# One-hot comparisons against the lane number on the vector engine: SBUF scalar with an accumulator output instead of a PSUM broadcast operand

A Trainium2 kernel in raw Bass, reviewed for correctness before it was run.

## The reference

~~~python
import numpy as np
import jax
import jax.numpy as jnp
def _softmax(x, axis=-1):
    return jax.nn.softmax(x, axis=axis)
def _gelu(x):
    return jax.nn.gelu(x, approximate=True)
def _silu(x):
    return jax.nn.silu(x)
def _sigmoid(x):
    return jax.nn.sigmoid(x)
def _layernorm(x, axis=-1, eps=1e-05):
    m = jnp.mean(x, axis=axis, keepdims=True)
    v = jnp.var(x, axis=axis, keepdims=True)
    return (x - m) / jnp.sqrt(v + eps)
def _scatter_add(tgt, idx, src, axis=0):
    return tgt.at[idx].add(src)
def _segment_sum(src, seg, n):
    return jax.ops.segment_sum(src, seg, n)
kernel_name = 'mk_gnn_resnorm_d4_gnn_r8_b88964'
def setup_inputs(seed: int=0):
    np.random.seed(seed)
    _w = jnp.asarray
    def _rec_inputs():
        import jax
        import jax.numpy as jnp
        _gk = jax.random.key(seed)
        x = -0.0001006 + 1 * jax.random.normal(jax.random.fold_in(_gk, 1), (12500, 48), jnp.float32)
        _s = jax.random.randint(jax.random.fold_in(_gk, 2), (100000,), 0, 12500, jnp.int32)
        _d = jax.random.randint(jax.random.fold_in(_gk, 3), (100000,), 0, 12500, jnp.int32)
        _loop = jnp.arange(12500, dtype=jnp.int32)
        src = jnp.concatenate([_s, _d, _loop])
        dst = jnp.concatenate([_d, _s, _loop])
        _o = jnp.argsort(dst, stable=True)
        src = src[_o]
        dst = dst[_o]
        edge_attr_48 = -4.21973e-05 + 0.999841 * jax.random.normal(jax.random.fold_in(_gk, 12), (212500, 48), jnp.float32)
        edge_weight = jax.random.uniform(jax.random.fold_in(_gk, 14), (212500,), jnp.float32, 0.0, 0.999998)
        return (x, src, dst, edge_attr_48, edge_weight)
    x, src, dst, edge_attr_48, edge_weight = _rec_inputs()
    def _L0_gnn_setup():
        import jax, jax.numpy as jnp
        import numpy as np
        N_NODES = 12500
        N_EDGES = 200000
        D_FEAT = 48
        key = jax.random.key(seed)
        k1, k2, k3, k4 = jax.random.split(key, 4)
        node_feat = jax.random.normal(k1, (N_NODES, D_FEAT), dtype=jnp.float32)
        edge_feat = jax.random.normal(k2, (N_EDGES, D_FEAT), dtype=jnp.float32)
        src = jax.random.randint(k3, (N_EDGES,), 0, N_NODES, dtype=jnp.int32)
        dst = jax.random.randint(k4, (N_EDGES,), 0, N_NODES, dtype=jnp.int32)
        eps = jnp.zeros((1,), dtype=jnp.float32)
        return {'node_feat': node_feat, 'edge_feat': edge_feat, 'src': src, 'dst': dst, 'eps': eps}
    _L0_gnn_all = _L0_gnn_setup()
    _L0_gnn_in = {k: v for k, v in _L0_gnn_all.items() if k in ('eps',)}
    del _L0_gnn_all
    def _L1_gnn_setup():
        import jax, jax.numpy as jnp
        import numpy as np
        N_NODES = 12500
        N_EDGES = 200000
        D_FEAT = 48
        N_LAYERS = 2
        key = jax.random.key(seed)
        k1, k2, k3 = jax.random.split(key, 3)
        row = jax.random.randint(k1, (N_EDGES,), 0, N_NODES, dtype=jnp.int32)
        col = jax.random.randint(k2, (N_EDGES,), 0, N_NODES, dtype=jnp.int32)
        x = jax.random.normal(k3, (N_NODES, D_FEAT), dtype=jnp.float32)
        return {'row': row, 'col': col, 'x': x}
    _L1_gnn_all = _L1_gnn_setup()
    _L1_gnn_in = {k: v for k, v in _L1_gnn_all.items() if k in ()}
    del _L1_gnn_all
    def _L2_gnn_setup():
        import jax, jax.numpy as jnp
        import numpy as np
        N_NODES = 12500
        N_EDGES = 200000
        D_IN = 48
        D_H = 48
        D_OUT = 48
        def _graph_conv(x, src, dst, w_rel, w_root, b, num_nodes):
            agg = jax.ops.segment_sum(x[src], dst, num_segments=num_nodes)
            return agg @ w_rel + x @ w_root + b
        key = jax.random.key(seed)
        ks = jax.random.split(key, 8)
        s = 0.05
        x = jax.random.normal(ks[0], (N_NODES, D_IN), dtype=jnp.float32)
        edge_index = jax.random.randint(ks[1], (2, N_EDGES), 0, N_NODES, dtype=jnp.int64)
        w_rel1 = jax.random.normal(ks[2], (D_IN, D_H), dtype=jnp.float32) * s
        w_root1 = jax.random.normal(ks[3], (D_IN, D_H), dtype=jnp.float32) * s
        b1 = jax.random.normal(ks[4], (D_H,), dtype=jnp.float32) * s
        w_rel2 = jax.random.normal(ks[5], (D_H, D_OUT), dtype=jnp.float32) * s
        w_root2 = jax.random.normal(ks[6], (D_H, D_OUT), dtype=jnp.float32) * s
        b2 = jax.random.normal(ks[7], (D_OUT,), dtype=jnp.float32) * s
        return {'x': x, 'edge_index': edge_index, 'w_rel1': w_rel1, 'w_root1': w_root1, 'b1': b1, 'w_rel2': w_rel2, 'w_root2': w_root2, 'b2': b2}
    _L2_gnn_all = _L2_gnn_setup()
    _L2_gnn_in = {k: v for k, v in _L2_gnn_all.items() if k in ('w_rel1', 'w_root1', 'b1', 'w_rel2', 'w_root2', 'b2')}
    del _L2_gnn_all
    def _L3_gnn_setup():
        import jax, jax.numpy as jnp
        import numpy as np
        N_NODES = 12500
        N_EDGES = 200000
        D_IN = 48
        D_OUT = 48
        key = jax.random.key(seed)
        k1, k2, k3, k4, k5 = jax.random.split(key, 5)
        x = jax.random.normal(k1, (N_NODES, D_IN), dtype=jnp.float32)
        init_range = np.sqrt(6.0 / (D_IN + D_OUT)).astype(np.float32)
        w = jax.random.uniform(k2, (D_IN, D_OUT), dtype=jnp.float32, minval=-init_range, maxval=init_range)
        b = jnp.zeros((D_OUT,), dtype=jnp.float32)
        edge_src = jax.random.randint(k3, (N_EDGES,), 0, N_NODES, dtype=jnp.int32)
        edge_dst = jax.random.randint(k4, (N_EDGES,), 0, N_NODES, dtype=jnp.int32)
        adj_vals = jax.random.uniform(k5, (N_EDGES,), dtype=jnp.float32)
        return {'x': x, 'w': w, 'b': b, 'edge_src': edge_src, 'edge_dst': edge_dst, 'adj_vals': adj_vals}
    _L3_gnn_all = _L3_gnn_setup()
    _L3_gnn_in = {k: v for k, v in _L3_gnn_all.items() if k in ('w', 'b')}
    del _L3_gnn_all
    return {'x': x, 'src': src, 'dst': dst, 'edge_attr_48': edge_attr_48, 'edge_weight': edge_weight, 'L0_gnn_eps': _L0_gnn_in['eps'], 'L2_gnn_w_rel1': _L2_gnn_in['w_rel1'], 'L2_gnn_w_root1': _L2_gnn_in['w_root1'], 'L2_gnn_b1': _L2_gnn_in['b1'], 'L2_gnn_w_rel2': _L2_gnn_in['w_rel2'], 'L2_gnn_w_root2': _L2_gnn_in['w_root2'], 'L2_gnn_b2': _L2_gnn_in['b2'], 'L3_gnn_w': _L3_gnn_in['w'], 'L3_gnn_b': _L3_gnn_in['b']}
def reference(x, src, dst, edge_attr_48, edge_weight, L0_gnn_eps, L2_gnn_w_rel1, L2_gnn_w_root1, L2_gnn_b1, L2_gnn_w_rel2, L2_gnn_w_root2, L2_gnn_b2, L3_gnn_w, L3_gnn_b):
    import jax
    import jax.numpy as jnp
    def _L0_gnn_ref(node_feat, edge_feat, src, dst, eps):
        import jax, jax.numpy as jnp
        import numpy as np
        N_NODES = 12500
        N_EDGES = 200000
        D_FEAT = 48
        m = jax.nn.relu(node_feat[src] + edge_feat)
        neigh = jax.ops.segment_sum(m, dst, num_segments=N_NODES)
        return (1.0 + eps[0]) * node_feat + neigh
    def _L1_gnn_ref(row, col, x):
        import jax, jax.numpy as jnp
        import numpy as np
        N_NODES = 12500
        N_EDGES = 200000
        D_FEAT = 48
        N_LAYERS = 2
        n = x.shape[0]
        loop = jnp.arange(n, dtype=row.dtype)
        r = jnp.concatenate([row, loop])
        c = jnp.concatenate([col, loop])
        deg = jax.ops.segment_sum(jnp.ones(r.shape, dtype=x.dtype), r, num_segments=n)
        dinv = jnp.where(deg > 0, jax.lax.rsqrt(deg), 0.0)
        w = dinv[r] * dinv[c]
        for _ in range(N_LAYERS):
            x = jax.ops.segment_sum(w[:, None] * x[c], r, num_segments=n)
        return x
    def _L2_gnn_ref(x, edge_index, w_rel1, w_root1, b1, w_rel2, w_root2, b2):
        import jax, jax.numpy as jnp
        import numpy as np
        N_NODES = 12500
        N_EDGES = 200000
        D_IN = 48
        D_H = 48
        D_OUT = 48
        def _graph_conv(x, src, dst, w_rel, w_root, b, num_nodes):
            agg = jax.ops.segment_sum(x[src], dst, num_segments=num_nodes)
            return agg @ w_rel + x @ w_root + b
        src, dst = (edge_index[0], edge_index[1])
        n = x.shape[0]
        h = jax.nn.relu(_graph_conv(x, src, dst, w_rel1, w_root1, b1, n))
        out = _graph_conv(h, src, dst, w_rel2, w_root2, b2, n)
        return out
    def _L3_gnn_ref(x, w, b, edge_src, edge_dst, adj_vals):
        import jax, jax.numpy as jnp
        import numpy as np
        N_NODES = 12500
        N_EDGES = 200000
        D_IN = 48
        D_OUT = 48
        xw = jnp.matmul(x, w)
        msgs = adj_vals[:, None] * xw[edge_src]
        agg = jax.ops.segment_sum(msgs, edge_dst, num_segments=N_NODES)
        return jax.nn.relu(agg + b)
    edge_index = jnp.stack([src, dst])
    x = _layernorm(x + _L0_gnn_ref(x, edge_attr_48, src, dst, L0_gnn_eps), axis=-1)
    x = _layernorm(x + _L1_gnn_ref(src, dst, x), axis=-1)
    x = _layernorm(x + _L2_gnn_ref(x, edge_index, L2_gnn_w_rel1, L2_gnn_w_root1, L2_gnn_b1, L2_gnn_w_rel2, L2_gnn_w_root2, L2_gnn_b2), axis=-1)
    x = _layernorm(x + _L3_gnn_ref(x, L3_gnn_w, L3_gnn_b, src, dst, edge_weight), axis=-1)
    return x
_drawn_inputs = setup_inputs
def setup_inputs(seed=0):
    import zlib
    import numpy as np
    out = dict(_drawn_inputs(seed))
    spreads = {'L3_gnn_b': (0.0, 0.731)}
    factors = {'L2_gnn_b2': 3.458}
    for name, (base, spread) in spreads.items():
        noise = np.random.default_rng([zlib.crc32(name.encode()), seed]).standard_normal(out[name].shape)
        drawn = base * np.exp(spread * noise) if base else spread * noise
        out[name] = jnp.asarray(drawn.astype(out[name].dtype))
    for name, factor in factors.items():
        out[name] = (out[name] * factor).astype(out[name].dtype)
    return out
~~~

## The kernel before

This version passed the check below.

Parts that the change does not touch are left out, as marked.

~~~python
import concourse.bass as bass
from concourse import mybir
from contextlib import ExitStack
F32 = mybir.dt.float32
BF16 = mybir.dt.bfloat16
I32 = mybir.dt.int32
U8 = mybir.dt.uint8
ALU = mybir.AluOpType
ACT = mybir.ActivationFunctionType
AX = mybir.AxisListType
N, E, D = 12500, 212500, 48
P = 128
NB = 98
NBX = NB + 1
FULL = N // NB
REST = N - FULL * NB
EFULL = E // P
ETAIL = E - EFULL * P
K = 8
T = 128
GB = 5
RING = 2 * GB
UNITS_MOST = (E + (K - 1) * NB * NB) // K
BATCHES = RING * -(-((UNITS_MOST + (T - 1) * NB) // T) // RING)
U = BATCHES * T
ROW = D + 4
META = 3
NOBODY = 255
RC = 4
RS = 4
RB = 2 * RS
EC = RC * RB * -(-(EFULL + 1) // (RC * RB))
CC = 16
CI = 8
QB = 7
LAG = 4
BLOCKS = 30
EPS = 1e-5
W3 = 3 * D
WHOLE = 12582912.0
DST, SRC = 0, 1
PASSES = [(DST, "edge"), (SRC, "plain"), (SRC, "plain"), (DST, "plain"), (DST, "plain"), (DST, "weight")]
# ... lines 43 to 52 left out
def gnn_program(nc, x_in, src_in, dst_in, ea_in, w_in, eps_in, w_rel1, w_root1, b1, w_rel2, w_root2, b2,
# ... lines 54 to 56 left out
    with ExitStack() as ctx:
        def sb(name, shape, dt=F32):
            return ctx.enter_context(nc.sbuf_tensor(name, shape, dt))
        def sem(name):
            return ctx.enter_context(nc.semaphore(name))
        DUMMIES = P * RC
        rows_dram = nc.dram_tensor("edge_rows", (U * K + DUMMIES, ROW), F32).ap()
        meta_dram = nc.dram_tensor("unit_rows", (2 * U, META), I32).ap()
        shift_dram = nc.dram_tensor("cell_shift", (NB, NB), F32).ap()
        block_dram = nc.dram_tensor("blocks_by_edge", (EC, 2, P), BF16).ap()
        part_dram = [nc.dram_tensor(f"parts_by_slot{k}", (BATCHES, T * K), U8).ap() for k in range(2)]
        unit_dram = nc.dram_tensor("messages_in_parts", (2 * U, K * W3), BF16).ap()
        ones = sb("ones", [128, 128])
        before = sb("before", [128, 128])
        ident = sb("ident", [128, 128])
        ident_b = sb("ident_b", [128, 128], BF16)
        later = sb("later", [128, 128], BF16)
        lane_c = sb("lane_c", [128, NBX * CI], BF16)
        lane_k = sb("lane_k", [128, P * K], BF16)
        lane = sb("lane", [128, NB])
        here = sb("here", [128, 1])
        minus1 = sb("minus1", [128, 1])
        lane_ck = lane_c[:, :].rearrange("p (m c) -> p m c", c=CI)
        lane_mk = lane_k[:, :].rearrange("p (m k) -> p m k", k=K)
        ND = NB * D
        V3_N = NB * W3 // 2
        BIG = sb("BIG", [128, 4 * ND + V3_N])
        X, H, AGG = BIG[:, 0:ND], BIG[:, ND:2 * ND], BIG[:, 2 * ND:3 * ND]
        V3_WORDS = BIG[:, 3 * ND:3 * ND + V3_N]
        V3 = V3_WORDS.bitcast(BF16)
        TMP = BIG[:, 3 * ND + V3_N:4 * ND + V3_N]
        stat = sb("stat", [P, 4, NB])
        dinv = sb("dinv", [P, NB])
        eps_sb = sb("eps_sb", [P, 1])
        weights = sb("weights", [P, 3, D])
        edge = V3_WORDS[:, 0:4 * EC].rearrange("p (c k) -> p c k", k=4)
        field = {"src_part": edge[:, :, 0], "dst_part": edge[:, :, 1], "weight": edge[:, :, 2], "dst_blk": edge[:, :, 3]}
        part = [field["dst_part"], field["src_part"]]
        node_i = [AGG[:, k * EC:(k + 1) * EC].bitcast(I32) for k in range(2)]
        filling = AGG[:, 2 * EC:2 * EC + 2 * K * ROW].rearrange("p (k c) -> p k c", c=ROW)
        w_load, level = H[:, 0:EC], H[:, EC:2 * EC]
        blk = [sb(f"blk{k}", [P, EC], BF16) for k in range(2)]
        pad = sb("pad", [P, EC - EFULL], BF16)
        count = sb("count", [NB, NB])
# ... lines 101 to 103 left out
        first = [sb(f"first{k}", [NB, NB]) for k in range(2)]
        place = sb("place", [NBX, NBX])
        tot_i = sb("tot_i", [NB, 1], I32)
        tot = sb("tot", [NB, 1])
        start = sb("start", [NB, 1])
        batch_no = sb("batch_no", [NB, BATCHES])
        begun = sb("begun", [NB, BATCHES])
        dzero = sb("dzero", [NBX, NBX])
        batch_block = [sb(f"batch_block{k}", [1, BATCHES], I32) for k in range(2)]
        slot_part = [sb(f"slot_part{k}", [128, BATCHES, K], BF16) for k in range(2)]
# ... lines 114 to 127 left out
        WORK_N = 11400
        WORK = sb("WORK", [128, WORK_N])
        used = [0]
        def carve(parts, shape, dt=F32):
# ... lines 132 to 145 left out
            return a
        oh_count = [[carve(P, [CC // CI, NBX, CI], BF16) for _ in range(2)] for _ in range(2)]
        turned = [carve(P, [EC // P, P], BF16) for k in range(2)]
        used[0] = 0
# ... lines 150 to 152 left out
        seen = [carve(P, [RC]) for _ in range(RB)]
        blk_row = [carve(P, [RC, 2, P], BF16) for _ in range(RS)]
        ohT = [carve(NBX, [RC, 2, P], BF16) for _ in range(RS)]
        ohT_f = [carve(NBX, [RC * P]) for _ in range(RS)]
        oh = [[carve(P, [NBX, RC], BF16) for _ in range(RS)] for _ in range(2)]
        picked = TMP[:, 0:RC * NBX].rearrange("p (a b) -> p a b", b=NBX)
        junk = TMP[:, RC * NBX:RC * NBX + RC * P]
        zeros = TMP[:, ND - K * W3:ND]
        used[0] = 0
        hit = [carve(128, [GB, NB]) for _ in range(2)]
        used[0] = 0
        part_u8 = WORK[:, 1024:1024 + -(-BATCHES * K // 128) * 32].bitcast(U8)
        SEL = [carve(128, [T * K], BF16) for _ in range(GB)]
        part_row = [carve(128, [GB, T * K], U8) for _ in range(2)]
        msg = [carve(128, [K, W3], BF16) for _ in range(RING)]
        pair_sum = [carve(P, [2, D]) for _ in range(GB)]
        select = [s.rearrange("p (k u) -> p k u", k=K) for s in SEL]
        onehot = [s.rearrange("p (m k) -> p m k", k=K) for s in SEL]
        z = [H[:, j * K * D:(j + 1) * K * D].rearrange("p (k f) -> p k f", f=D) for j in range(GB)]
        junk_sel = H[:, GB * K * D:GB * K * D + T * K // 2].bitcast(BF16)
        used[0] = GB * T * K // 2 + 2 * GB * T * K // 4
        tT = [carve(P, [QB * P]) for _ in range(2)]
        beside = [carve(P, [QB, 2 * D]) for _ in range(2)]
        used[0] = 0
        turned_degree = [carve(P, [P]) for _ in range(3)]
        turned_begun = [carve(P, [NB]) for _ in range(3)]
        PSUM = ctx.enter_context(nc.psum_tensor("psum", [128, 8 * 512], F32))
        bank = [PSUM[:, k * 512:(k + 1) * 512] for k in range(8)]
        here_p = bank[7][:, 511:512]
        s_edges, s_x, s_small, s_const = sem("edges_loaded"), sem("x_loaded"), sem("small_loaded"), sem("constants_ready")
        s_fill, s_filled, s_split = sem("fill_ready"), sem("dram_filled"), sem("nodes_split")
        s_zeroed = sem("messages_zeroed")
        s_pool_turn, s_sp_turn = sem("gpsimd_turn"), sem("sync_turn")
        s_dve = sem("vector_step")
        s_coh, s_cmm, s_cnt = sem("count_onehots_ready"), sem("count_onehots_used"), sem("cells_counted")
        s_turn, s_turned, s_blkdram = sem("blocks_turned"), sem("turned_copied"), sem("blocks_written")
        s_tab, s_tabmm = sem("table_operand_ready"), sem("table_product_ready")
        s_shift, s_shiftw, s_shiftb = sem("shifts_ready"), sem("shifts_written"), sem("shifts_on_all_lanes")
        s_load = [sem(f"edge_rows_loaded{g}") for g in range(RB)]
        s_blkrow = [sem(f"block_rows_loaded{g}") for g in range(RS)]
        s_roh, s_rf, s_look = sem("rank_onehots_ready"), sem("rank_onehots_widened"), sem("cells_looked_up")
        s_eq, s_rank, s_fin = sem("equal_cells_found"), sem("ranks_summed"), sem("places_moved_on")
        s_meta, s_at = sem("edge_fields_staged"), sem("edge_slots_ready")
        s_scat = [sem(f"edges_scattered{g}") for g in range(RB)]
        s_rows = [sem(f"rows_loaded{s}") for s in range(2)]
        s_took, s_found = sem("slot_fields_taken"), sem("unit_shifts_found")
        s_pturn, s_pcopy, s_pdram = sem("slot_parts_turned"), sem("turned_parts_copied"), sem("slot_parts_written")
        s_target, s_uscat, s_mback, s_mcopied = (sem("unit_targets_ready"), sem("unit_rows_scattered"),
                                                 sem("unit_rows_loaded"), sem("unit_rows_taken"))
        s_value = sem("node_values_ready")
# ... lines 203 to 219 left out
        TURNS = EC // (RC * RB)
        COUNTS = EC // (2 * CC)
        PAIRS = BATCHES // RING
        QUADS = NB // QB
        CHUNKS = [(a, min(a + 128, BATCHES)) for a in range(0, BATCHES, 128)]
# ... lines 225 to 227 left out
        FILLS = BATCHES // RING
        zero_v = unit_dram[0:U, :].rearrange("(i p w u) c -> p i w (u c)", p=128, w=RING // 2, u=2)
        meta_v = meta_dram[0:U, :].rearrange("(p t) c -> p (t c)", p=128)
        PARTS = BATCHES * K
        FULLP, RESTP = PARTS // 128, PARTS % 128
        part_rows = [d.rearrange("t (k p) -> (t k) p", k=K) for d in part_dram]
        ea_c = ea_in[0:EFULL * P, :].rearrange("(p c) f -> p c f", p=P)
        ROOTED = [2 * D, 2 * D, D]
        BIASED = [2 * D, 2 * D, 64]
# ... lines 237 to 240 left out
        def plain_before(q):
            return BATCHES * sum(kind == "plain" for _, kind in PASSES[:q])
        def cut_before(q):
            return BATCHES * q - plain_before(q)
        block = ctx.enter_context(nc.Block())
        @block.sync
        def _(sp):
# ... lines 248 to 257 left out
            sp.dma_start(X[FULL:FULL + 1, 0:REST * D], x_in[FULL * NB:N, :].rearrange("(p b) f -> p (b f)", p=1)).then_inc(s_x, 16)
            for t, (root, rel, b) in enumerate(((w_root1, w_rel1, b1), (w_root2, w_rel2, b2), (w3, None, b3))):
                sp.dma_start(weights[0:D, t, :], root).then_inc(s_small, 16)
                if rel is not None:
                    sp.dma_start(weights[D:2 * D, t, :], rel).then_inc(s_small, 16)
                sp.dma_start(weights[BIASED[t]:BIASED[t] + 1, t, :], b.rearrange("(a n) -> a n", a=1)).then_inc(s_small, 16)
            sp.dma_start(eps_sb[:, :], eps_in.rearrange("(a n) -> a n", a=1).to_broadcast([P, 1])).then_inc(s_small, 16)
            sp.wait_ge(s_turned, 2 * (EC // P))
            for k in range(2):
# ... lines 267 to 270 left out
            def load_columns(i, tail=False):
                for g in range(RB):
                    n = i * RB + g
                    wait_past(sp, s_roh, n - (RS - 1))
                    sp.sem_inc(s_sp_turn, 1)
                    sp.dma_start(blk_row[g % RS].rearrange("p c k m -> p (c k m)"),
                                 block_dram[ds(n * RC, RC), :, :].rearrange("c k m -> (c k m)")
                                 .unsqueeze(0).to_broadcast([P, RC * 2 * P])).then_inc(s_blkrow[g % RS], 16)
                    wait_past(sp, s_scat[g], i * (16 * RC))
                    sp.sem_inc(s_sp_turn, 1)
# ... lines 281 to 286 left out
            sp.wait_ge(s_shiftw, 16)
            sp.dma_start(shift, shift_dram.rearrange("a b -> (a b)").unsqueeze(0).to_broadcast([128, NB * NB])).then_inc(s_shiftb, 16)
            def load_rows(i, s):
                sp.dma_start(rows[s].rearrange("p t k c -> p t (k c)"),
# ... lines 291 to 301 left out
            rounds(sp, PAIRS, load_fields)
            for q, (d, kind) in enumerate(PASSES):
                def load_parts(i, s):
                    sp.dma_start(part_row[s].rearrange("p a b -> p (a b)"),
                                 part_dram[1 - d][ds(i * RING + s * GB, GB), :].rearrange("t n -> (t n)")
                                 .unsqueeze(0).to_broadcast([P, GB * T * K])).then_inc(s_prow[s], 16)
                def load_more(i):
                    for s in range(2):
                        sp.wait_ge(s_sel, i * RING + (s + 1) * GB + q * BATCHES)
                        sp.sem_inc(s_sp_turn, 1)
                        load_parts(i + 1, s)
                        if kind == "edge":
                            sp.wait_ge(s_z, i * RING + (s + 1) * GB)
                            sp.sem_inc(s_sp_turn, 1)
# ... lines 316 to 329 left out
                for s in range(2):
                    load_parts(0, s)
                    if kind == "edge":
                        load_rows(0, s)
                rounds(sp, PAIRS - 1, load_more)
# ... lines 335 to 343 left out
        def _(pool):
            pool.iota(meta_w[:, :, META - 1], [[T, BATCHES]], base=U, channel_multiplier=1).then_inc(s_const, 1)
            pool.iota(lane_ck, [[1, NBX], [0, CI]], base=0, channel_multiplier=0,
                      allow_small_or_imprecise_dtypes=True).then_inc(s_const, 1)
            pool.iota(here[:, :], [[1, 1]], base=0, channel_multiplier=1,
                      allow_small_or_imprecise_dtypes=True).then_inc(s_const, 1)
            pool.memset(ident[:, :], 1.0).then_inc(s_const, 1)
            pool.memset(ident_b[:, :], 1.0).then_inc(s_const, 1)
            pool.wait_ge(s_const, 5)
            for m in (ident, ident_b):
                pool.affine_select(out=m[:, :], in_=m[:, :], compare_op=ALU.is_equal, fill=0.0, base=0,
                                   pattern=[[1, 128]], channel_multiplier=-1).then_inc(s_const, 1)
            pool.memset(ones[:, :], 1.0).then_inc(s_const, 1)
# ... lines 357 to 370 left out
            def scatter_rows(i):
                for g in range(RB):
# ... lines 373 to 377 left out
                    for j in range(RC):
                        pool.indirect_dma_start(
                            rows_dram, bass.IndirectOffsetOnAxis(ap=at_stage[g][:, j:j + 1], axis=0),
                            row_buf[g][:, j, :], None).then_inc(s_scat[g], 16)
            rounds(pool, TURNS, scatter_rows)
            pool.iota(u_here, [[T, BATCHES]], base=0, channel_multiplier=1,
# ... lines 384 to 391 left out
            def scatter_units(t):
                pool.indirect_dma_start(
                    meta_dram, bass.IndirectOffsetOnAxis(ap=target_i[:, t:t + 1], axis=0),
                    meta_w[:, t, :], None).then_inc(s_uscat, 16)
            for q, (d, kind) in enumerate(PASSES):
                if q == 0:
                    pool.wait_ge(s_zeroed, 16 * FILLS)
                for t in range(BATCHES):
# ... lines 400 to 407 left out
                    pool.indirect_dma_start(
                        unit_dram, bass.IndirectOffsetOnAxis(ap=goal[1 - d][:, t:t + 1], axis=0),
                        msg[c].rearrange("p k f -> p (k f)"), None).then_inc(s_store[c], 16)
                if q == 0:
                    pool.wait_ge(s_uscat, 16 * BATCHES)
                    pool.dma_start(unit_meta[:, :], meta_v).then_inc(s_mback, 16)
        @block.scalar
        def _(act):
            act.wait_ge(s_fill, 2)
            act.dma_start(fill_v, filling.rearrange("p k c -> p (k c)").unsqueeze(1)
                          .to_broadcast([128, BATCHES // 2, 2 * K * ROW])).then_inc(s_filled, 16)
            for k in range(2):
                for c in range(EC // P):
# ... lines 421 to 424 left out
            def sum_ranks(i, g):
                n = i * RB + g
                for j in range(RC):
                    act.wait_ge(s_eq, n * RC + (j + 1))
                    wait_past(act, s_rank, n * RC + j)
                    act.activation(junk[:, 0:(j + 1) * P], bank[2 + j % 2][:, 0:(j + 1) * P], ACT.Relu,
                                   bias=minus1[:, :], accum_out=rank[g][:, j:j + 1]).then_inc(s_rank, 1)
            def rank_edges(i):
                for g in range(RB):
                    n = i * RB + g
                    act.wait_ge(s_roh, n + 1)
                    wait_past(act, s_look, n - (RS - 1))
                    act.copy(ohT_f[g % RS].rearrange("p (c m) -> p c m", m=P), ohT[g % RS][:, :, DST, :]).then_inc(s_rf, 1)
                    wait_past(act, s_scat[g], i * (16 * RC))
                    act.copy(row_buf[g][:, :, D:ROW], edge[:, ds(n * RC, RC), :]).then_inc(s_meta, 1)
# ... lines 440 to 444 left out
            def fill_messages(i):
                act.dma_start(zero_v[:, ds(i, 1), :, :].rearrange("p i w c -> p (i w) c"),
                              zeros.bitcast(BF16).unsqueeze(1).to_broadcast([128, RING // 2, 2 * K * W3])).then_inc(s_zeroed, 16)
            def rank_and_fill(i):
                rank_edges(i)
# ... lines 450 to 501 left out
            for q, (d, kind) in enumerate(PASSES):
# ... lines 503 to 514 left out
                def cut_high(i, c):
                    n = i * RING + (c + cut_before(q))
                    act.wait_ge(s_z, n + 1)
                    wait_past(act, s_store[c], i * 16 + 16 * PAIRS * q)
                    act.activation(msg[c][:, :, 0:D], z[c % GB], ACT.Relu if kind == "edge" else ACT.Copy).then_inc(s_high, 1)
                def cut_middle(i, c):
                    n = i * RING + (c + cut_before(q))
                    act.wait_ge(s_rest, n + 1)
                    act.copy(msg[c][:, :, D:2 * D], z[c % GB]).then_inc(s_mid, 1)
                def add_degrees(i, c):
                    t = i * RING + c
                    act.wait_ge(s_sel, t + 1)
                    wait_past(act, s_deg, t)
                    act.activation(junk_sel, SEL[c % GB], ACT.Relu, accum_out=degree[:, ds(t, 1)]).then_inc(s_deg, 1)
                def cut_messages(i):
                    for c in range(RING):
# ... lines 531 to 563 left out
        def _(pe):
# ... lines 565 to 583 left out
            pe.wait_ge(s_const, 16)
            pe.matmul(bank[0][0:NBX, 0:NBX], ident[0:NBX, 0:NBX], dzero[:, :], start=False, stop=True).then_inc(s_cnt, 1)
            tabs = [0]
            def product(out_, a, b, transpose=False):
# ... lines 588 to 598 left out
            def rank_edges(i):
                for g in range(RB):
# ... lines 601 to 610 left out
                    for j in range(RC):
# ... lines 612 to 615 left out
                        pe.matmul(b[:, me], ident_b[:, :], later[:, :], start=False, stop=False)
                        pe.matmul(b[:, upto], ohT[r][:, j, SRC, :], ohT[r][:, 0:j + 1, SRC, :], start=False, stop=True).then_inc(s_eq, 1)
            rounds(pe, TURNS, rank_edges)
            def count_degrees():
# ... lines 620 to 663 left out
            batch_regs = [pe.alloc_register(f"batch_block{k}") for k in range(BLOCKS)]
            for q, (d, kind) in enumerate(PASSES):
                pe.wait_ge(s_value, q + 1)
                if q < 2:
                    pe.wait_ge(s_pcopy, (q + 1) * (-(-PARTS // 512) + 1))
                def select_rows(first_t, n):
                    its_block = load_blocks(pe, batch_regs[0:n], batch_block[1 - d][0:1, ds(first_t, n)])
                    for at in range(n):
                        t, c, b = first_t + at, at % RING, its_block[at]
                        pe.wait_ge(s_sel, t + (1 + q * BATCHES))
                        if kind != "plain":
                            wait_past(pe, s_z, t + (cut_before(q) - (GB - 1)))
                        for k in range(K):
                            if kind == "plain":
                                if k % 3 == 0:
                                    wait_past(pe, s_staged[k // 3], t + (plain_before(q) - 1))
# ... lines 680 to 709 left out
        def _(dve):
# ... lines 711 to 746 left out
            for d in (DST, SRC):
                step(v.tensor_scalar(level, node_i[d], 1.0 / NB, 0.5 / NB - 0.5, ALU.mult, ALU.add))
                step(v.tensor_scalar(level, level, WHOLE, None, ALU.add))
                step(v.tensor_scalar(part[d], level, -WHOLE, None, ALU.add))
                step(v.scalar_tensor_tensor(blk[d][:, :], part[d], -float(NB), node_i[d], ALU.mult, ALU.add))
                step(v.tensor_tensor(blk[d][:, EFULL:EC], blk[d][:, EFULL:EC], pad[:, :], ALU.max))
                v.sem_inc(s_split, 1)
            dve.wait_ge(s_const, 3)
            def equal(out_, lanes, ids):
                return v.tensor_tensor(out_, lanes, ids.unsqueeze(1).to_broadcast(list(out_.shape)), ALU.is_equal)
            def count_onehots(i):
                for s in range(2):
                    wait_past(dve, s_cmm, i * 2 + (s - 1))
                    cols = ds(i * (2 * CC) + s * CC, CC)
                    for k in range(2):
                        m = v.tensor_tensor(oh_count[s][k], lane_ck.unsqueeze(1).to_broadcast([P, CC // CI, NBX, CI]),
                                            blk[k][:, cols].rearrange("p (h c) -> p h c", c=CI).unsqueeze(2)
                                            .to_broadcast([P, CC // CI, NBX, CI]), ALU.is_equal)
                    m.then_inc(s_coh, 1)
            rounds(dve, COUNTS, count_onehots)
# ... lines 767 to 776 left out
            for o in (DST, SRC):
                if o == SRC:
                    product()
                    step(v.tensor_copy(count[:, :], bank[1][0:NB, 0:NB]))
                step(v.tensor_scalar(units_i[:, :], count[:, :], float(K - 1), None, ALU.add))
                step(v.tensor_scalar(units_i[:, :], units_i[:, :], kbits, None, ALU.arith_shift_right))
                step(v.tensor_copy(units[:, :], units_i[:, :]))
                step(v.tensor_tensor_scan(run[:, :], units[:, :], units[:, :], 0.0, ALU.add, ALU.max))
                step(v.tensor_scalar(tot_i[:, :], run[:, NB - 1:NB], float(T - 1), None, ALU.add))
                step(v.tensor_scalar(tot_i[:, :], tot_i[:, :], tbits, None, ALU.arith_shift_right))
                step(v.tensor_copy(tot[:, :], tot_i[:, :]))
                product()
                step(v.tensor_copy(start[:, :], bank[1][0:NB, 128:129]))
                step(v.tensor_tensor(run[:, :], run[:, :], units[:, :], ALU.subtract))
                step(v.tensor_scalar(tot[:, :], start[:, :], float(T), None, ALU.mult))
                step(v.tensor_scalar(first[o][:, :], run[:, :], tot[:, 0:1], None, ALU.add))
                step(v.tensor_scalar(begun[:, :], batch_no[:, :], start[:, 0:1], None, ALU.is_ge))
                product()
                step(v.tensor_scalar(batch_block[o][:, :], bank[7][0:1, 0:BATCHES], -1.0, None, ALU.add))
            product()
            step(v.tensor_scalar(place[0:NB, 0:NB], bank[1][0:NB, 0:NB], float(K), None, ALU.mult))
            product()
            step(v.tensor_tensor(run[:, :], bank[1][0:NB, 0:NB], first[SRC][:, :], ALU.subtract))
            v.engine_nop().then_inc(s_shift, 1)
            dve.wait_ge(s_blkdram, 32)
            def rank_onehots(i, g):
                n = i * RB + g
                dve.wait_ge(s_blkrow[g % RS], i * 32 + (g // RS + 1) * 16)
                wait_past(dve, s_eq, (n - (RS - 1)) * RC)
                v.tensor_tensor(ohT[g % RS].rearrange("p c k m -> p (c k m)"),
                                blk_row[g % RS][0:NBX, :, :, :].rearrange("p c k m -> p (c k m)"),
                                here_p[0:NBX, :].to_broadcast([NBX, RC * 2 * P]), ALU.is_equal)
                for k in range(2):
                    m = equal(oh[k][g % RS], lane_ck[:, :, 0:RC], blk[k][:, ds(n * RC, RC)])
                m.then_inc(s_roh, 1)
            def rank_finish(i, g, mark):
                n = i * RB + g
                dve.wait_ge(s_look, n + 1)
                v.tensor_tensor(place[:, :], place[:, :], bank[0][0:NBX, 0:NBX], ALU.add)
                mark(v.tensor_tensor(picked, bank[1][:, 0:RC * NBX].rearrange("p (a b) -> p a b", b=NBX),
                                     oh[SRC][g % RS].rearrange("p b a -> p a b"), ALU.mult))
                v.sem_inc(s_fin, 1)
                mark(v.tensor_reduce(seen[g], picked, AX.X, ALU.add))
            def rank_slots(i, g):
                n = i * RB + g
                dve.wait_ge(s_rank, n * RC + RC)
                wait_past(dve, s_scat[g], i * (16 * RC))
                v.tensor_tensor(at_stage[g], seen[g], rank[g], ALU.add).then_inc(s_at, 1)
            def rank_edges(i, mark):
                for g in range(RB):
                    rank_onehots(i, g)
                    if g > 0:
                        rank_finish(i, g - 1, mark)
                    elif not isinstance(i, int):
                        rank_finish(i - 1, RB - 1, mark)
                    if g > 1:
                        rank_slots(i, g - 2)
                    elif not isinstance(i, int):
                        rank_slots(i - 1, RB - 2 + g)
            step(v.tensor_copy(here_p, here[:, :]))
            stepped_rounds(TURNS, 2 * RB, rank_edges)
            rank_finish(TURNS - 1, RB - 1, step)
            rank_slots(TURNS - 1, RB - 2)
            rank_slots(TURNS - 1, RB - 1)
            dve.wait_ge(s_rank, TURNS * RB * RC)
            dve.wait_ge(s_shiftb, 16)
            def find_shifts(i, mark):
                its_block = load_blocks(dve, batch_regs, batch_block[SRC][0:1, ds(i * RING, RING)])
                for s in range(2):
                    cols = ds(i * RING + s * GB, GB)
                    dve.wait_ge(s_rows[s], i * 16 + 16)
                    wait_past(dve, s_found, i * 2 + (s - 1))
                    for j in range(GB):
                        v.scalar_tensor_tensor(hit[s][:, j, :], lane[:, :], rows[s][:, j, 0, D + 3:D + 4],
                                               shift[:, ds(its_block[s * GB + j] * NB, NB)], ALU.is_equal, ALU.mult)
                    mark(v.tensor_copy(u_dblk[:, cols], rows[s][:, :, 0, D + 3]))
                    v.tensor_reduce(u_shift[:, cols], hit[s], AX.X, ALU.add).then_inc(s_found, 1)
            stepped_rounds(PAIRS, 2, find_shifts)
            dve.wait_ge(s_found, 2 * PAIRS)
            dve.wait_ge(s_const, 19)
            step(v.tensor_scalar(u_valid, u_dblk, float(NB), None, ALU.is_lt))
            step(v.tensor_tensor(u_shift, u_shift, u_here, ALU.add))
            step(v.tensor_tensor(u_a, u_shift, u_trash, ALU.subtract))
            step(v.tensor_tensor(u_a, u_a, u_valid, ALU.mult))
            step(v.tensor_tensor(goal[SRC][:, :], u_a, u_trash, ALU.add))
            step(v.tensor_scalar(u_a, u_shift, 1.0 / T, 0.5 / T - 0.5, ALU.mult, ALU.add))
            step(v.tensor_scalar(u_a, u_a, WHOLE, None, ALU.add))
            step(v.tensor_scalar(u_a, u_a, -WHOLE, None, ALU.add))
            step(v.scalar_tensor_tensor(u_shift, u_a, -float(T), u_shift, ALU.mult, ALU.add))
            step(v.scalar_tensor_tensor(u_shift, u_shift, float(BATCHES), u_a, ALU.mult, ALU.add))
# ... lines 867 to 875 left out
            def per_node(a):
                return a.unsqueeze(2).to_broadcast([P, NB, D])
            X3, A3, H3, T3 = blocks(X), blocks(AGG), blocks(H), blocks(TMP)
            V3b = V3.rearrange("p (b f) -> p b f", f=W3)
# ... lines 880 to 894 left out
            def layernorm():
                step(v.tensor_reduce(stat[:, 0, :], X3, AX.X, ALU.add))
                step(v.tensor_scalar(stat[:, 0, :], stat[:, 0, :], 1.0 / D, None, ALU.mult))
                step(v.tensor_tensor(X3, X3, per_node(stat[:, 0, :]), ALU.subtract))
                step(v.tensor_tensor(T3, X3, X3, ALU.mult))
# ... lines 900 to 903 left out
            def transform(t, take):
                wide = BIASED[t]
                for k in range(2):
                    if t == 2:
                        step(v.memset(tT[k][32:wide, :], 0.0))
                    step(v.memset(tT[k][wide:wide + 1, :], 1.0))
                v.sem_inc(s_ones, 1)
                v.sem_inc(s_node, 1)
                for r in range(QUADS):
                    dve.wait_ge(s_mm, t * QUADS + r + 1)
                    take(slice(r * QB * D, (r + 1) * QB * D), bank[4 + r % 2][:, 0:QB * D]).then_inc(s_mmu, 1)
                dve.wait_ge(s_mmu, (t + 1) * QUADS)
            for q, (d, kind) in enumerate(PASSES):
                def selector(i, c):
                    t = i * RING + c
                    if c % GB == 0:
                        dve.wait_ge(s_prow[c // GB], i * 16 + (q * PAIRS + 1) * 16)
                    wait_past(dve, s_spread, t + (q * BATCHES - (GB - 1)))
                    if kind == "edge":
                        wait_past(dve, s_deg, t - (GB - 1))
                    if kind == "plain":
                        m = v.tensor_tensor(SEL[c % GB], part_row[c // GB][:, c % GB, :], here_p.to_broadcast([128, T * K]), ALU.is_equal)
                    else:
                        m = v.tensor_scalar(SEL[c % GB], part_row[c // GB][:, c % GB, :], here[:, 0:1], None, ALU.is_equal)
                    m.then_inc(s_sel, 1)
                def form(i, c):
                    n = i * RING + (c + cut_before(q))
                    dve.wait_ge(s_spread, i * RING + (c + 1 + q * BATCHES))
                    wait_past(dve, s_low, n - (GB - 1))
                    got = bank[c % GB][:, 0:K * D].rearrange("p (k f) -> p k f", f=D)
                    if kind == "edge":
                        dve.wait_ge(s_rows[c // GB], i * 16 + (PAIRS + 1) * 16)
                        m = v.tensor_tensor(z[c % GB], got, rows[c // GB][:, c % GB, :, 0:D], ALU.add)
                    else:
                        m = v.tensor_tensor(z[c % GB], got, w_s[:, ds(i * RING + c, 1), :].rearrange("p a k -> p (a k)")
                                            .unsqueeze(2).to_broadcast([128, K, D]), ALU.mult)
                    m.then_inc(s_z, 1)
                def take_high(i, c):
                    n = i * RING + (c + cut_before(q))
                    dve.wait_ge(s_high, n + 1)
                    if kind == "edge":
                        m = v.scalar_tensor_tensor(z[c % GB], z[c % GB], 0.0, msg[c][:, :, 0:D], ALU.max, ALU.subtract)
                    else:
                        m = v.tensor_tensor(z[c % GB], z[c % GB], msg[c][:, :, 0:D], ALU.subtract)
                    m.then_inc(s_rest, 1)
                def cut_low(i, c):
                    n = i * RING + (c + cut_before(q))
                    dve.wait_ge(s_mid, n + 1)
                    v.tensor_tensor(msg[c][:, :, 2 * D:W3], z[c % GB], msg[c][:, :, D:2 * D], ALU.subtract).then_inc(s_low, 1)
                def select_messages(i):
                    for c in range(RING):
                        selector(i, c)
                        for lag, stage in () if kind == "plain" else ((1, form), (2, take_high), (3, cut_low)):
                            if c >= lag:
                                stage(i, c - lag)
                            elif not isinstance(i, int):
                                stage(i - 1, RING + c - lag)
                if kind == "plain":
                    step(v.tensor_copy(here_p, here[:, :]))
                rounds(dve, PAIRS, select_messages)
                if kind != "plain":
                    for lag, stage in enumerate((form, take_high, cut_low)):
                        for c in range(RING - lag - 1, RING):
                            stage(PAIRS - 1, c)
                dve.wait_ge(s_spread, (q + 1) * BATCHES)
                def reduce_pair(t):
                    n, c = t + q * BATCHES, t % RING
                    dve.wait_ge(s_sum, n + 2)
                    wait_past(dve, s_added, n + 2 - RING)
                    v.tensor_reduce(pair_sum[c // 2], bank[c // 2][:, 0:2 * W3]
                                    .rearrange("p (a c f) -> p a f c", a=2, c=3), AX.X, ALU.add).then_inc(s_reduced, 1)
                def add_sum(t, b):
                    n, c = t + q * BATCHES, t % RING
                    dve.wait_ge(s_reduced, n // 2 + 1)
                    wait_past(dve, s_added, n)
                    o = AGG[:, ds(b * D, D)]
                    v.tensor_tensor(o, o, pair_sum[c // 2][:, c % 2, :], ALU.add).then_inc(s_added, 1)
                if q == 0:
                    dve.wait_ge(s_mcopied, 1)
                for t in range(BATCHES + LAG):
# ... lines 984 to 994 left out
                if q == 0:
                    dve.wait_ge(s_small, 16 * 9)
                    step(v.tensor_scalar(eps_sb[:, :], eps_sb[:, :], 1.0, None, ALU.add))
                    step(v.scalar_tensor_tensor(AGG, X, eps_sb[:, 0:1], AGG, ALU.mult, ALU.add))
                    step(v.tensor_tensor(X, X, AGG, ALU.add))
# ... lines 1000 to 1008 left out
                    step(v.tensor_tensor(dinv[:, 0:NB - 1], stat[:, 3, 0:NB - 1], stat[:, 3, 1:NB], ALU.subtract))
                    step(v.tensor_scalar(dinv[:, :], dinv[:, :], 1.0, None, ALU.add))
                    inverse_root(dinv[:, :])
                    step(v.tensor_tensor(H3, X3, per_node(dinv[:, :]), ALU.mult))
# ... lines 1013 to 1020 left out
                elif q == 3:
                    transform(0, lambda at, got: v.tensor_scalar(H[:, at], got, 0.0, None, ALU.max))
                elif q == 4:
                    transform(1, lambda at, got: v.tensor_tensor(X[:, at], X[:, at], got, ALU.add))
# ... lines 1025 to 1033 left out
_INS = ["x", "src", "dst", "edge_attr_48", "edge_weight", "L0_gnn_eps", "L2_gnn_w_rel1", "L2_gnn_w_root1",
        "L2_gnn_b1", "L2_gnn_w_rel2", "L2_gnn_w_root2", "L2_gnn_b2", "L3_gnn_w", "L3_gnn_b"]
def kernel(**inputs):
# ... lines 1037 to 1042 left out
    for name in _INS:
        a = _np.ascontiguousarray(inputs[name])
        arrays[f"in_{name}_dram"] = a
        args.append(nc.dram_tensor(f"in_{name}_dram", a.shape, _mybir.dt.from_np(a.dtype), kind="ExternalInput").ap())
    args.append(nc.dram_tensor("out_0_dram", (N, D), F32, kind="ExternalOutput").ap())
# ... lines 1048 to 1051 left out
~~~

## The change

The rank one-hots and the selectors of the plain passes compare a loaded row with each lane's own number. They did so with a two-input `tensor_tensor` whose second input was a lane column kept in PSUM. The new form is a `tensor_scalar` against `here` in SBUF with an accumulator output into a small scratch tensor `many`. That keeps the instruction out of the two-port modes that block GpSimd's descriptor writing, while dropping the PSUM operand, the copies that refreshed it and the reserved column of bank 7.

~~~diff
--- before.py
+++ after.py
@@ -75,8 +75,9 @@
         lane_k = sb("lane_k", [128, P * K], BF16)
         lane = sb("lane", [128, NB])
         here = sb("here", [128, 1])
         minus1 = sb("minus1", [128, 1])
+        many = sb("many", [128, 2])
         lane_ck = lane_c[:, :].rearrange("p (m c) -> p m c", c=CI)
         lane_mk = lane_k[:, :].rearrange("p (m k) -> p m k", k=K)
         ND = NB * D
         V3_N = NB * W3 // 2
@@ -177,9 +178,8 @@
         turned_degree = [carve(P, [P]) for _ in range(3)]
         turned_begun = [carve(P, [NB]) for _ in range(3)]
         PSUM = ctx.enter_context(nc.psum_tensor("psum", [128, 8 * 512], F32))
         bank = [PSUM[:, k * 512:(k + 1) * 512] for k in range(8)]
-        here_p = bank[7][:, 511:512]
         s_edges, s_x, s_small, s_const = sem("edges_loaded"), sem("x_loaded"), sem("small_loaded"), sem("constants_ready")
         s_fill, s_filled, s_split = sem("fill_ready"), sem("dram_filled"), sem("nodes_split")
         s_zeroed = sem("messages_zeroed")
         s_pool_turn, s_sp_turn = sem("gpsimd_turn"), sem("sync_turn")
@@ -802,11 +802,11 @@
             def rank_onehots(i, g):
                 n = i * RB + g
                 dve.wait_ge(s_blkrow[g % RS], i * 32 + (g // RS + 1) * 16)
                 wait_past(dve, s_eq, (n - (RS - 1)) * RC)
-                v.tensor_tensor(ohT[g % RS].rearrange("p c k m -> p (c k m)"),
-                                blk_row[g % RS][0:NBX, :, :, :].rearrange("p c k m -> p (c k m)"),
-                                here_p[0:NBX, :].to_broadcast([NBX, RC * 2 * P]), ALU.is_equal)
+                v.tensor_scalar(ohT[g % RS].rearrange("p c k m -> p (c k m)"),
+                                blk_row[g % RS][0:NBX, :, :, :].rearrange("p c k m -> p (c k m)"), here[0:NBX, 0:1], None, ALU.is_equal,
+                                ALU.add, accum_out=many[0:NBX, g % 2:g % 2 + 1])
                 for k in range(2):
                     m = equal(oh[k][g % RS], lane_ck[:, :, 0:RC], blk[k][:, ds(n * RC, RC)])
                 m.then_inc(s_roh, 1)
             def rank_finish(i, g, mark):
@@ -832,9 +832,8 @@
                     if g > 1:
                         rank_slots(i, g - 2)
                     elif not isinstance(i, int):
                         rank_slots(i - 1, RB - 2 + g)
-            step(v.tensor_copy(here_p, here[:, :]))
             stepped_rounds(TURNS, 2 * RB, rank_edges)
             rank_finish(TURNS - 1, RB - 1, step)
             rank_slots(TURNS - 1, RB - 2)
             rank_slots(TURNS - 1, RB - 1)
@@ -921,9 +920,10 @@
                     wait_past(dve, s_spread, t + (q * BATCHES - (GB - 1)))
                     if kind == "edge":
                         wait_past(dve, s_deg, t - (GB - 1))
                     if kind == "plain":
-                        m = v.tensor_tensor(SEL[c % GB], part_row[c // GB][:, c % GB, :], here_p.to_broadcast([128, T * K]), ALU.is_equal)
+                        m = v.tensor_scalar(SEL[c % GB], part_row[c // GB][:, c % GB, :], here[:, 0:1], None, ALU.is_equal,
+                                            ALU.add, accum_out=many[:, c % 2:c % 2 + 1])
                     else:
                         m = v.tensor_scalar(SEL[c % GB], part_row[c // GB][:, c % GB, :], here[:, 0:1], None, ALU.is_equal)
                     m.then_inc(s_sel, 1)
                 def form(i, c):
@@ -957,10 +957,8 @@
                             if c >= lag:
                                 stage(i, c - lag)
                             elif not isinstance(i, int):
                                 stage(i - 1, RING + c - lag)
-                if kind == "plain":
-                    step(v.tensor_copy(here_p, here[:, :]))
                 rounds(dve, PAIRS, select_messages)
                 if kind != "plain":
                     for lag, stage in enumerate((form, take_high, cut_low)):
                         for c in range(RING - lag - 1, RING):
~~~

## The check

The check is the build for the chip, then a run in the instruction-level simulator with its race detector on. The run must end, and the outputs must be finite and agree with the reference within bounds. The ways it can end:

A. it passes
B. a data race: two accesses to the same memory (SBUF, PSUM or DRAM) that nothing orders, a PSUM bank conflict among them
C. a semaphore race: a wait that different increments can meet, or an increment or clear that is not ordered with a wait and can change what the wait sees
D. deadlock or hang: instructions wait on each other for ever, whether the build finds the cycle, the simulator stops, or the run times out
E. NaN or inf turns up in an output or on the way
F. wrong values: finite, but they differ from the reference by more than the check allows
G. a read of memory that was never written or still holds another tile's data, or an access out of bounds
H. the build refuses the kernel: no space, an operand or instruction that the hardware rules do not allow, or a check of the builder such as low-precision accumulation
I. the chip stops the program with an error

## The review, before the run

**What changes.** `here_p` and its refreshing copies go. `many`, [128, 2] F32, is new: only the vector engine writes it and nothing reads it. The Trainium skill's SBUF page excludes the accumulator form of `tensor_scalar` from the two-port modes, so the purpose is sound.

**Values.** `is_equal` against `here[:, 0:1]` gives the same 0/1 result as before. The cut passes already use this comparison on the same U8 rows. The extra `ALU.add` should act only as the reduction for `accum_out`. The accumulator is F32, and counts up to 1024 are exact. `many` is never initialised, but nothing reads it, and the ACT accumulator outputs are used without a memset too.

**`here`.** GpSimd writes it as the third `s_const` increment, and the vector engine has passed `dve.wait_ge(s_const, 3)`. Safe.

**Removed steps.** No producer or consumer of another buffer visibly depended on the copies into `here_p`. The shown neighbours, such as the subtraction into `run`, carry their own `step`. Semaphore totals other than the step count are unchanged, so no new deadlock shows.

**Space.** Two more words per partition. A refusal is unlikely.

**`many` in `rank_onehots`.** Column `g % 2` is written again two groups later; RB = 8 is even, so the parity holds across trips. Between those writes `rank_finish(i, g - 1, mark)` runs, with its `s_look` wait and marked instructions. The marked `picked` product follows the earlier one-hot in the same queue, so its completion covers that write. Ordered.

**`many` in the plain selector.** Here `form`, `take_high` and `cut_low` are absent, so selectors run one after another. Column `c % 2` is rewritten at t + 2, and RING = 10 keeps the parity across trips. The waits before selector t are:

- `wait_past(dve, s_spread, t + (q * BATCHES - (GB - 1)))`. With GB = 5 this asks for t − 4 spreads in the pass, so it covers selectors up to t − 5.
- `s_prow[c // GB]` at c = 0 or 5. Its reload follows an `s_sel` count from the previous trip, `i * RING + (s + 1) * GB`. For t = 10 that is selectors up to 4; for t = 15, up to 9.

Take t = 12. It writes `many[:, 0:1]`, last written at t = 10. The spread wait gives selectors 0 to 7 and the row wait gives 0 to 4. Neither wait covers the `s_sel` increment of selector 10. For t = 7 the previous writer is 5, and only selectors up to 2 are covered. The two-column rotation is shorter than the five-deep rotation of `SEL` that the spread wait protects.

**Does same-engine write-after-write count?** Program order is the only order left. Elsewhere on the vector and scalar engines this kernel never leaves such a pair to program order. The closest analogues are the ACT scratch outputs: `junk` has `wait_past(act, s_rank, n * RC + j)` and `junk_sel` has `wait_past(act, s_deg, t)`. Both wait for the engine's own previous instruction, and overwriting the scratch is the only visible reason.

On the vector engine, `hit` waits on its own `s_found` and `pair_sum` on its own `s_added`. The `mark` around the `u_dblk` copy suggests that one intervening operation was not trusted either. The skill's VectorE page says the pipeline drain is no visibility fence. It does say that one intervening operation removed the measured stale read, but that concerns silicon read-after-write, not the detector's ordering.

If the detector accepts in-order writes from one engine, the values are right and the version passes. Five columns indexed by `c % GB` would have matched the existing wait.

**Least trust:** `accum_out=many[:, c % 2:c % 2 + 1]` in the plain selector.

A 0.33, B 0.56, C 0.01, D 0.01, E 0.01, F 0.02, G 0.01, H 0.04, I 0.01

Forecast: B.

## The result

The version failed with a data race.

~~~text
RaceCondition: Single-core race (core 0)
WRITE(many) without proper synchronization with prior op WRITE(many) which is DVE instruction #6154, but this WRITE is only synchronized with DVE instructions through #6153.
Prior Instruction I-38881 : DVE TensorScalarPtr wait:S[messages_selected]>=366 out=[dt.bfloat16@WORK_set:[[22800, 128], [1, 1024]], dt.float32@many_set:[[2, 128], [1, 1]]] in=[dt.uint8@WORK_set+10240:[[45600, 128], [1, 1024]], dt.float32@here_set:[[1, 128], [1, 1]]] op0=AluOpType.is_equal reverse0=False op1=AluOpType.add reverse1=False apply_transpose=False is_tensor_scalar_addr=False is_scalar_tensor_tensor=False is_tensor_tensor_scan=False negate_second_output=False  update:S[selectors_ready]++1
Current Instruction I-38885 : DVE TensorScalarPtr wait:S[messages_selected]>=368 out=[dt.bfloat16@WORK_set+2048:[[22800, 128], [1, 1024]], dt.float32@many_set:[[2, 128], [1, 1]]] in=[dt.uint8@WORK_set+12288:[[45600, 128], [1, 1024]], dt.float32@here_set:[[1, 128], [1, 1]]] op0=AluOpType.is_equal reverse0=False op1=AluOpType.add reverse1=False apply_transpose=False is_tensor_scalar_addr=False is_scalar_tensor_tensor=False is_tensor_tensor_scan=False negate_second_output=False  update:S[selectors_ready]++1
~~~

## The repair

A later version passed the same check. Against the failing version:

~~~diff
--- before.py
+++ after.py
@@ -70,19 +70,19 @@
         before = sb("before", [128, 128])
         ident = sb("ident", [128, 128])
         ident_b = sb("ident_b", [128, 128], BF16)
         later = sb("later", [128, 128], BF16)
         lane_c = sb("lane_c", [128, NBX * CI], BF16)
         lane_k = sb("lane_k", [128, P * K], BF16)
         lane = sb("lane", [128, NB])
         here = sb("here", [128, 1])
         minus1 = sb("minus1", [128, 1])
-        many = sb("many", [128, 2])
+        many = sb("many", [128, GB])
         lane_ck = lane_c[:, :].rearrange("p (m c) -> p m c", c=CI)
         lane_mk = lane_k[:, :].rearrange("p (m k) -> p m k", k=K)
         ND = NB * D
         V3_N = NB * W3 // 2
         BIG = sb("BIG", [128, 4 * ND + V3_N])
         X, H, AGG = BIG[:, 0:ND], BIG[:, ND:2 * ND], BIG[:, 2 * ND:3 * ND]
         V3_WORDS = BIG[:, 3 * ND:3 * ND + V3_N]
         V3 = V3_WORDS.bitcast(BF16)
         TMP = BIG[:, 3 * ND + V3_N:4 * ND + V3_N]
@@ -798,20 +798,19 @@
             product()
             step(v.tensor_tensor(run[:, :], bank[1][0:NB, 0:NB], first[SRC][:, :], ALU.subtract))
             v.engine_nop().then_inc(s_shift, 1)
             dve.wait_ge(s_blkdram, 32)
             def rank_onehots(i, g):
                 n = i * RB + g
                 dve.wait_ge(s_blkrow[g % RS], i * 32 + (g // RS + 1) * 16)
                 wait_past(dve, s_eq, (n - (RS - 1)) * RC)
                 v.tensor_scalar(ohT[g % RS].rearrange("p c k m -> p (c k m)"),
-                                blk_row[g % RS][0:NBX, :, :, :].rearrange("p c k m -> p (c k m)"), here[0:NBX, 0:1], None, ALU.is_equal,
-                                ALU.add, accum_out=many[0:NBX, g % 2:g % 2 + 1])
+                                blk_row[g % RS][0:NBX, :, :, :].rearrange("p c k m -> p (c k m)"), here[0:NBX, 0:1], None, ALU.is_equal)
                 for k in range(2):
                     m = equal(oh[k][g % RS], lane_ck[:, :, 0:RC], blk[k][:, ds(n * RC, RC)])
                 m.then_inc(s_roh, 1)
             def rank_finish(i, g, mark):
                 n = i * RB + g
                 dve.wait_ge(s_look, n + 1)
                 v.tensor_tensor(place[:, :], place[:, :], bank[0][0:NBX, 0:NBX], ALU.add)
                 mark(v.tensor_tensor(picked, bank[1][:, 0:RC * NBX].rearrange("p (a b) -> p a b", b=NBX),
                                      oh[SRC][g % RS].rearrange("p b a -> p a b"), ALU.mult))
@@ -916,19 +915,19 @@
                 def selector(i, c):
                     t = i * RING + c
                     if c % GB == 0:
                         dve.wait_ge(s_prow[c // GB], i * 16 + (q * PAIRS + 1) * 16)
                     wait_past(dve, s_spread, t + (q * BATCHES - (GB - 1)))
                     if kind == "edge":
                         wait_past(dve, s_deg, t - (GB - 1))
                     if kind == "plain":
                         m = v.tensor_scalar(SEL[c % GB], part_row[c // GB][:, c % GB, :], here[:, 0:1], None, ALU.is_equal,
-                                            ALU.add, accum_out=many[:, c % 2:c % 2 + 1])
+                                            ALU.add, accum_out=many[:, c % GB:c % GB + 1])
                     else:
                         m = v.tensor_scalar(SEL[c % GB], part_row[c // GB][:, c % GB, :], here[:, 0:1], None, ALU.is_equal)
                     m.then_inc(s_sel, 1)
                 def form(i, c):
                     n = i * RING + (c + cut_before(q))
                     dve.wait_ge(s_spread, i * RING + (c + 1 + q * BATCHES))
                     wait_past(dve, s_low, n - (GB - 1))
                     got = bank[c % GB][:, 0:K * D].rearrange("p (k f) -> p k f", f=D)
                     if kind == "edge":
~~~

## Which parts matter

Each of these was run through the same check:

- only the part of the repair at lines 79 to 79 (from `many = sb("many", [128, 2])`) of the failing version: failed with a data race, as before
- only the part of the repair at lines 807 to 808 (from `blk_row[g % RS][0:NBX, :, :, :].rearrange("p c k m -> p (c k m)"), her`) of the failing version: failed with a data race, as before
- only the part of the repair at lines 925 to 925 (from `ALU.add, accum_out=many[:, c % 2:c % 2 + 1])`) of the failing version: was refused by the build ("IndexError: slice (Some(2), Some(3), None) for dimension 1 is out of range [0, 2] for [128, 2] /   line 961, in _: rounds(dve, PAIRS, select_messages) /   line 44, in rounds: body(0)")
- the repair without its part at lines 79 to 79 (from `many = sb("many", [128, 2])`) of the failing version: was refused by the build ("IndexError: slice (Some(2), Some(3), None) for dimension 1 is out of range [0, 2] for [128, 2] /   line 960, in _: rounds(dve, PAIRS, select_messages) /   line 44, in rounds: body(0)")
- the repair without its part at lines 807 to 808 (from `blk_row[g % RS][0:NBX, :, :, :].rearrange("p c k m -> p (c k m)"), her`) of the failing version: passed the check
- the repair without its part at lines 925 to 925 (from `ALU.add, accum_out=many[:, c % 2:c % 2 + 1])`) of the failing version: failed with a data race, as before

## Why

**The lines.** The plain branch of `selector` gained a second output, `accum_out=many[:, c % 2:c % 2 + 1]`, in a tensor declared as `many = sb("many", [128, 2])`. Columns alternate, so selector t + 2 writes the bytes that selector t wrote. The only wait on every trip is `wait_past(dve, s_spread, t + (q * BATCHES - (GB - 1)))`. With GB = 5 it reaches back to selector t − 5, which is enough for `SEL[c % GB]` but not for a two-column rotation.

**Which trips the message names.** UNITS_MOST is (212500 + 7·98·98) // 8 = 34966. (34966 + 127·98) // 128 is 370, already a multiple of RING = 10, so BATCHES is 370. In pass q = 1, the first plain pass, the wait value is t + 370 − 4. The tool prints `wait:S[messages_selected]>=366` for the prior write, so t = 0, and `>=368` for the current one, so t = 2. Here `messages_selected` is taken to be `s_spread`, whose creation is among the lines left out.

The operands agree. The current instruction's `WORK_set+2048` is two selectors of T·K = 1024 elements past the prior one's. Its row operand moves from `+10240` to `+12288`, two rows of 1024. Both print `many_set` with no offset, which is column 0.

**Order of events.**
- Selector 0 of the pass, the prior instruction, writes column 0 of `many`.
- Selector 1 writes column 1.
- Selector 2 waits for 368 spreads. Pass 0 alone supplies 370, so this wait says nothing about pass 1.
- `dve.wait_ge(s_prow[c // GB], ...)` runs only at c = 0 and c = 5.
- `form`, `take_high` and `cut_low` do not run in a plain pass.

Nothing therefore waits for selector 0 before selector 2 writes. The detector does not take the vector engine's program order as ordering these two writes. It finds the current write synchronized only "through #6153", one instruction before the prior write, #6154.

**The repair.** Lines 79 and 925 together give `many` GB columns and index it with `c % GB`. RING is a multiple of GB, so a column returns after five selectors. Selector t then waits for the spread of t − 5. In `select_rows` the tensor engine waits for `s_sel` at `t + (1 + q * BATCHES)` before it uses selector t. That increment belongs to the instruction that writes both `SEL` and `many`. The existing wait now orders the pair, so this is a cure. The exact place of the `s_spread` increment is left out.

The runs decide the parts. Line 79 alone still races, because the index is still `c % 2`. Line 925 alone is refused with an IndexError. The repair without either of them fails in the same two ways. Without lines 807–808 the repair passes.

Lines 807–808, which take the accumulator out of `rank_onehots`, therefore have nothing to do with this fault. Its `g % 2` rotation is accepted.

**Not settled.** No run shows the speed effect of dropping the accumulator from `rank_onehots`, nor why that was done.

## On a chip

Probably only the checker objects. The change itself introduces `many`, and every use in it is an output, so even if the two writes landed in the wrong order no result would change; this rests on the code. No chip run is shown, and the stale data that the Trainium skill's VectorE page measured with no semaphore between two vector instructions is a same-engine read-after-write, a pair this scratch never forms.

## The review in hindsight

The review was right, in both the letter and the line. The deciding step was setting the depth of the existing wait against the depth of the rotation: "The two-column rotation is shorter than the five-deep rotation of `SEL` that the spread wait protects." It then looked for evidence that program order on the vector or scalar engine does not count, and found it in the waits on `junk`, `junk_sel`, `hit` and `pair_sum`.

It worked the case with t = 12 against t = 10 and with t = 7 against t = 5. The tool stopped earlier, at t = 2 against t = 0 of the first plain pass, by the same arithmetic.

It also cleared `rank_onehots`, because a marked `rank_finish` instruction lies between two writes of one column. The run of the repair without lines 807–808 passed, which bears out the clearance but does not show which wait orders the pair. Its remark that five columns indexed by `c % GB` would match the wait describes the repair without lines 807–808, which passed.

## What to carry to other kernels

When an instruction gains a second output, give that output its own count: how many trips until its bytes are written again, and which wait reaches back that far. A scratch result that nobody reads is still a write, and this race detector does not let program order on the vector engine order two such writes. One fix, which passed here, is to rotate the scratch as deep as the buffer that the same instruction writes and that an existing wait already protects; check that the wait does follow that instruction's own completion. Change the allocation and the index together, since either alone failed here.
